# A change to a kernel

A Trainium2 kernel in Tile. Each change is traced through the code before it is run; then its result is given, and at the end why.

## The inputs

From the reference program:

~~~python
kernel_name = 'mk_prb_d1_jaxref_r2_d10c29'
_drawn_inputs = setup_inputs
def setup_inputs(seed: int=0):
    np.random.seed(seed)
    _w = jnp.asarray
    def _L0_attn_setup():
        import jax, jax.numpy as jnp
        import numpy as np
        B, S, D, H = (4, 1024, 512, 16)
        HD = D // H
        key = jax.random.key(seed)
        ks = jax.random.split(key, 5)
        s = 1.0 / np.sqrt(D)
        return {'x': jax.random.normal(ks[0], (B, S, D), dtype=jnp.float32), 'W_attn': jax.random.normal(ks[1], (D, 3 * D), dtype=jnp.float32) * s, 'b_attn': jnp.zeros((3 * D,), dtype=jnp.float32), 'W_proj': jax.random.normal(ks[2], (D, D), dtype=jnp.float32) * s, 'b_proj': jnp.zeros((D,), dtype=jnp.float32)}
    _L0_attn_in = _L0_attn_setup()
    def _L0_ffn_setup():
        import jax, jax.numpy as jnp
        import numpy as np
        BLOCK = 16
        _GRID = jnp.array([0.0, 0.5, 1.0, 1.5, 2.0, 3.0, 4.0, 6.0], dtype=jnp.float32)
        _MID = jnp.array([0.25, 0.75, 1.25, 1.75, 2.5, 3.5, 5.0], dtype=jnp.float32)
        def fp4_quant_dequant(x):
            shape = x.shape
            xb = x.reshape(shape[:-1] + (shape[-1] // BLOCK, BLOCK))
            scale = jnp.max(jnp.abs(xb), axis=-1, keepdims=True) / 6.0
            scale = jnp.maximum(scale, jnp.float32(1e-12))
            xn = xb / scale
            idx = jnp.searchsorted(_MID, jnp.abs(xn))
            q = _GRID[idx] * jnp.sign(xn) * scale
            return q.reshape(shape)
        def fp4_linear(x, w):
            xq = fp4_quant_dequant(x)
            wq = fp4_quant_dequant(w)
            return jnp.einsum('bsk,nk->bsn', xq, wq)
        key = jax.random.key(seed)
        k1, k2, k3, k4 = jax.random.split(key, 4)
        H, I = (512, 1408)
        x = jax.random.normal(k1, (4, 2048, H), dtype=jnp.float32)
        w_gate = jax.random.normal(k2, (I, H), dtype=jnp.float32) * 0.02
        w_up = jax.random.normal(k3, (I, H), dtype=jnp.float32) * 0.02
        w_down = jax.random.normal(k4, (H, I), dtype=jnp.float32) * 0.02
        return {'x': x, 'w_gate': w_gate, 'w_up': w_up, 'w_down': w_down}
    _L0_ffn_in = _L0_ffn_setup()
    _d = {'L0_attn_x': _L0_attn_in['x'], 'L0_attn_W_attn': _L0_attn_in['W_attn'], 'L0_attn_b_attn': _L0_attn_in['b_attn'], 'L0_attn_W_proj': _L0_attn_in['W_proj'], 'L0_attn_b_proj': _L0_attn_in['b_proj'], 'L0_ffn_w_gate': _L0_ffn_in['w_gate'], 'L0_ffn_w_up': _L0_ffn_in['w_up'], 'L0_ffn_w_down': _L0_ffn_in['w_down']}
    _x0 = _d['L0_attn_x']
    _d['L0_attn_x'] = jax.random.normal(jax.random.fold_in(jax.random.key(seed), 1), (8, 1024, 512), dtype=_x0.dtype)
    del _x0
    return _d
def setup_inputs(seed=0):
    import zlib
    import numpy as np
    out = dict(_drawn_inputs(seed))
    spreads = {'L0_attn_b_attn': (0.0, 0.1), 'L0_attn_b_proj': (0.0, 0.1)}
    factors = {}
    for name, (base, spread) in spreads.items():
        noise = np.random.default_rng([zlib.crc32(name.encode()), seed]).standard_normal(out[name].shape)
        drawn = base * np.exp(spread * noise) if base else spread * noise
        out[name] = jnp.asarray(drawn.astype(out[name].dtype))
    for name, factor in factors.items():
        out[name] = (out[name] * factor).astype(out[name].dtype)
    return out
~~~

## The kernel

This version passes the check below.

~~~python
import itertools
from contextlib import ExitStack
import concourse.bass as bass
import concourse.tile as tile
from concourse import mybir
from concourse.masks import make_causal_mask, make_identity
from concourse._compat import with_exitstack
F32 = mybir.dt.float32
F32R = mybir.dt.float32r
BF16 = mybir.dt.bfloat16
I32 = mybir.dt.int32
AF = mybir.ActivationFunctionType
ALU = mybir.AluOpType
AX = mybir.AxisListType
PSUM = bass.MemoryType.PSUM
DRAM = bass.MemoryType.DRAM
P = 128
HEADS = 16
BLOCK = 16
EPS = 1e-5
MASKED = -1e30
@with_exitstack
def kernel_body(
    ctx: ExitStack,
    tc: tile.TileContext,
    x: bass.AP,
    w_attn: bass.AP,
    b_attn: bass.AP,
    w_proj: bass.AP,
    b_proj: bass.AP,
    w_gate: bass.AP,
    w_up: bass.AP,
    w_down: bass.AP,
    out: bass.AP,
):
    nc = tc.nc
    B, S, D = x.shape
    I = w_gate.shape[0]
    HD = D // HEADS
    NC = D // P
    NI = I // P
    NT = S // P
    QT = 2
    QW = QT * P
    HPC = P // HD
    HU = 2
    NU = HEADS // HU
    assert NU == NT
    QG = 4
    W = QG * P
    VW = HD + 1
    AHEAD = 10
    LAG = 8
    SCALE = HD**-0.5
    CW = 4 * P
    chunks = [(c, min(CW, I - c)) for c in range(0, I, CW)]
    const = ctx.enter_context(tc.tile_pool(name="const", bufs=1))
    p1 = ctx.enter_context(tc.tile_pool(name="p1", bufs=1))
    p2 = ctx.enter_context(tc.tile_pool(name="p2", bufs=2))
    p3 = ctx.enter_context(tc.tile_pool(name="p3", bufs=3))
    p4 = ctx.enter_context(tc.tile_pool(name="p4", bufs=4))
    p5 = ctx.enter_context(tc.tile_pool(name="p5", bufs=5))
    p8 = ctx.enter_context(tc.tile_pool(name="p8", bufs=8))
    dram = ctx.enter_context(tc.tile_pool(name="dram", bufs=4, space=DRAM))
    ps_g = ctx.enter_context(tc.tile_pool(name="ps_g", bufs=6, space=PSUM))
    ps_a = ctx.enter_context(tc.tile_pool(name="ps_a", bufs=1, space=PSUM))
    ident = const.tile([P, P], F32, name="ident")
    make_identity(nc, ident)
    mask = const.tile([P, P], F32, name="mask")
    make_causal_mask(nc, mask, mask_val=MASKED)
    power = const.tile([P, 1], F32, name="power")
    nc.gpsimd.memset(power, -0.5)
    pick_f = p1.tile([P, HPC, P], F32, name="full")
    pick = const.tile([P, HPC, P], F32R, name="pick")
    nc.gpsimd.memset(pick_f, 0.0)
    for k in range(HPC):
        nc.gpsimd.memset(pick_f[k * HD : (k + 1) * HD, k, :], 1.0)
    nc.vector.tensor_copy(pick, pick_f)
    shifts = []
    for k in range(2):
        sh = const.tile([P, QG, P], F32, name=f"shift{k}")
        nc.gpsimd.memset(sh, 0.0)
        shifts.append(sh)
    v_out = const.tile([P, QT, HEADS // 2, VW], F32, name="v")
    nc.gpsimd.memset(v_out, 1.0)
    bqk = const.tile([P, 2, NC], F32, name="bqk")
    bv = const.tile([P, NC], F32, name="bv")
    bp = const.tile([P, D], F32, name="bp")
    wgT = const.tile([P, NC, I], F32, name="wgT")
    wuT = const.tile([P, NC, I], F32, name="wuT")
    wdT = const.tile([P, NI, D], F32, name="wdT")
    wa_in = w_attn.rearrange("(c p) f -> p c f", p=P)
    wp_in = w_proj.rearrange("(c p) f -> p c f", p=P)
    clock = [0.0]
    waiting_list = []
    class Later:
        def __init__(self, us, action):
            self.due, self.action = clock[0] + us, action
            waiting_list.append(self)
        def now(self):
            if self.action is not None:
                action, self.action = self.action, None
                action()
    def passed(us):
        clock[0] += us
        for entry in [e for e in waiting_list if e.due <= clock[0]]:
            waiting_list.remove(entry)
            entry.now()
    class Ring:
        def __init__(self, pool, name, src, count=None):
            self.pool, self.name, self.src, self.count = pool, name, src, count
            self.cols = itertools.cycle(range(0, src.shape[2], 2 * P))
            self.loaded = []
        def load(self):
            if self.count is not None:
                self.count -= 1
                if self.count < 0:
                    return
            col = next(self.cols)
            w = self.pool.tile([P, NC, 2 * P], F32, name=self.name)
            nc.sync.dma_start(out=w, in_=self.src[:, :, col : col + 2 * P])
            self.loaded.append(w)
        def take(self):
            return self.loaded.pop(0)
    ring_a = Ring(p2, "wa", wa_in, B * NT // QT * 3 * D // (2 * P))
    ring_p = Ring(p1, "wp", wp_in)
    def load_biases():
        nc.sync.dma_start(out=bv, in_=b_attn[2 * D : 3 * D].rearrange("(c p) -> p c", p=P))
        nc.sync.dma_start(out=bp, in_=b_proj.partition_broadcast(P))
        wide = p1.tile([P, NC, P], F32, name="xqT")
        nc.vector.tensor_copy(wide, bv.unsqueeze(2).broadcast_to([P, NC, P]))
        for half in range(2):
            wp = ring_p.take()
            pb = ps_g.tile([P, 2 * P], F32, name="g")
            for c in range(NC):
                nc.tensor.matmul(pb, lhsT=wide[:, c, :], rhs=wp[:, c, :], start=(c == 0), stop=(c == NC - 1))
            cols = slice(half * 2 * P, (half + 1) * 2 * P)
            nc.vector.tensor_tensor(bp[:, cols], pb, bp[:, cols], ALU.add)
            ring_p.load()
    def quantised(src, w, xs, spreader=None):
        nb = w // BLOCK
        blocks = lambda a: a.rearrange("p (n e) -> p n e", e=BLOCK)
        spread = lambda a: a.unsqueeze(2).broadcast_to([P, nb, BLOCK])
        scale = p4.tile([P, CW // BLOCK], F32, name="scale")[:, :nb]
        inv = p4.tile([P, CW // BLOCK], F32, name="inv")[:, :nb]
        nc.vector.tensor_reduce(scale, blocks(src), AX.X, ALU.max, apply_absolute_value=True)
        nc.vector.tensor_scalar(scale, scale, 1.0 / 6.0, 1e-12, ALU.mult, ALU.max)
        nc.vector.reciprocal(inv, scale)
        nc.vector.tensor_scalar_mul(inv, inv, 1.0 - 2.0**-24)
        step = p2.tile([P, CW], F32, name="step")[:, :w]
        spreader = spreader or nc.vector
        spreader.tensor_tensor(blocks(xs), blocks(src), spread(inv), ALU.mult)
        nc.vector.tensor_scalar(
            step.bitcast(I32), xs.bitcast(I32), 0x7F800000, None, ALU.bitwise_and
        )
        nc.vector.tensor_scalar(step, step, 1.0, 1.5 * 2.0**22, ALU.max, ALU.mult)
        nc.vector.tensor_tensor(xs, xs, step, ALU.add)
        nc.vector.tensor_tensor(xs, xs, step, ALU.subtract)
        spreader.tensor_tensor(blocks(xs), blocks(xs), spread(scale), ALU.mult)
        return xs
    def transposed(dst, src, n, engine):
        pt = ps_g.tile([P, 512], F32, name="g")
        for i in range(n):
            nc.tensor.transpose(pt[:, i * P : (i + 1) * P], src[:, i * P : (i + 1) * P], ident)
        engine(dst, pt[:, : n * P].rearrange("p (n e) -> p n e", e=P))
    def weights_quantised():
        pieces = []
        for src, dst in ((w_gate, wgT), (w_up, wuT), (w_down, wdT)):
            rows, cols = src.shape
            for r in range(0, rows, P):
                for c in range(0, cols, CW):
                    pieces.append((src, dst, r, c, min(CW, cols - c)))
        def load(src, dst, r, c, w):
            raw = p3.tile([P, CW], F32, name="hid")[:, :w]
            nc.sync.dma_start(out=raw, in_=src[r : r + P, c : c + w])
            return raw
        loaded = [load(*piece) for piece in pieces[:2]]
        done = []
        for k, piece in enumerate(pieces):
            if k + 2 < len(pieces):
                loaded.append(load(*pieces[k + 2]))
            raw = loaded.pop(0)
            done.append((piece, quantised(raw, piece[4], raw, nc.gpsimd)))
            yield 0.0
            if k > 0 or k == len(pieces) - 1:
                for (_, dst, r, c, w), wq in done[: 2 if k == len(pieces) - 1 else 1]:
                    transposed(dst[:, c // P : (c + w) // P, r : r + P], wq, w // P, nc.scalar.copy)
                done.pop(0)
            yield 0.5
    def load_tokens(tl):
        tl.xt = p2.tile([P, D], F32, name="xt")
        nc.sync.dma_start(out=tl.xt, in_=x[tl.b, tl.t * P : (tl.t + 1) * P, :])
    def normed(tl):
        xt = tl.xt
        stats = p4.tile([P, 6], F32, name="stats")
        mv = p4.tile([P, 2], F32, name="mv")
        rstd = p4.tile([P, 1], F32, name="rstd")
        nc.vector.bn_stats(stats, xt)
        nc.vector.bn_aggr(mv, stats)
        nc.vector.tensor_scalar_add(rstd, mv[:, 1:2], EPS)
        nc.gpsimd.tensor_tensor(rstd, rstd, power, ALU.pow)
        nc.vector.tensor_scalar(xt, xt, mv[:, 0:1], rstd, ALU.subtract, ALU.mult)
        if tl.n >= NT:
            tl.xs = quantised(xt, D, p1.tile([P, CW], F32, name="xs"))
    def prepare(tl):
        i = tl.t % QT
        if i == 0:
            tl.batch.xnT = p1.tile([P, NC, QW], F32, name="xnT")
        transposed(tl.batch.xnT[:, :, i * P : (i + 1) * P], tl.xt, NC, nc.scalar.copy)
        yield 0.5
        if tl.n >= NT:
            yield from keep_quantised(tl, tl.xs)
        if tl.n + 2 < N:
            load_tokens(tiles[tl.n + 2])
        if tl.n + 1 < N:
            normed(tiles[tl.n + 1])
        if i == QT - 1:
            yield from project(tl.batch, tl.t // QT)
    def prepare_late(tl):
        xt = p3.tile([P, D], F32, name="res")
        nc.sync.dma_start(out=xt, in_=x[tl.b, tl.t * P : (tl.t + 1) * P, :])
        tl.xt = xt
        yield 0.5
        normed(tl)
        xq = quantised(tl.xt, D, tl.xt)
        yield 2.0
        yield from keep_quantised(tl, xq)
    kept = []
    stored = []
    def settle(entries):
        while entries:
            entries.pop().now()
    def keep_quantised(tl, xq):
        settle(kept)
        xqT = p1.tile([P, NC, P], F32, name="xqT")
        transposed(xqT, xq, NC, nc.scalar.copy)
        tl.xq = dram.tile([P, NC, P], F32, name="xq_kept", bufs=AHEAD + LAG + 4)
        kept.append(Later(2.0, lambda: nc.sync.dma_start(out=tl.xq, in_=xqT)))
        yield 0.5
    def project(batch, g):
        xnT = batch.xnT
        for s in range(2):
            for f in range(0, NC, 2):
                wa = ring_a.take()
                pq = ps_g.tile([P, 2, QW], F32, name="g")
                for j in range(2):
                    for c in range(NC):
                        nc.tensor.matmul(
                            pq[:, j, :],
                            lhsT=wa[:, c, j * P : (j + 1) * P],
                            rhs=xnT[:, c, :],
                            start=(c == 0),
                            stop=(c == NC - 1),
                        )
                ring_a.load()
                settle(stored)
                full = p1.tile([P, 2, QW], F32, name="full")
                for j in range(2):
                    nc.scalar.activation(
                        full[:, j, :],
                        pq[:, j, :],
                        AF.Identity,
                        bias=bqk[:, s, f + j : f + j + 1],
                        scale=SCALE if s == 0 else 1.0,
                    )
                high = p1.tile([P, 2, QW], F32R, name="high")
                low = p1.tile([P, 2, QW], F32R, name="low")
                nc.vector.tensor_copy(high, full)
                nc.vector.tensor_tensor(low, full, high.bitcast(F32), ALU.subtract)
                def store(s=s, f=f, high=high, low=low):
                    for piece, part in ((0, high), (1, low)):
                        nc.sync.dma_start(
                            out=batch.qk[s, piece, f : f + 2, :, g * QW : (g + 1) * QW].rearrange("f p t -> p f t"),
                            in_=part.bitcast(F32),
                        )
                stored.append(Later(4.0, store))
                yield 3.4
        for f in range(0, NC, 2):
            wa = ring_a.take()
            pv = ps_g.tile([P, QT, 2 * P], F32, name="g")
            for i in range(QT):
                for c in range(NC):
                    nc.tensor.matmul(
                        pv[:, i, :],
                        lhsT=xnT[:, c, i * P : (i + 1) * P],
                        rhs=wa[:, c, :],
                        start=(c == 0),
                        stop=(c == NC - 1),
                    )
            ring_a.load()
            settle(stored)
            nc.scalar.copy(v_out[:, :, :, :HD], pv.rearrange("p i (h d) -> p i h d", d=HD))
            def store(h0=f * HPC):
                nc.sync.dma_start(
                    out=batch.v[g * QT : (g + 1) * QT, :, h0 : h0 + HEADS // 2, :].rearrange("t p h e -> p t h e"),
                    in_=v_out,
                )
            stored.append(Later(3.0, store))
            yield 3.4
    def load_half(un, h):
        f, r0 = un.u * HU // HPC, un.u * HU % HPC
        for name, s, pieces, lst in (("qs", 0, (0, 0, 1, 1), un.qs), ("ks", 1, (0, 1, 0, 1), un.ks)):
            tl = p5.tile([P, HU, W], F32R, name=name)
            for g, piece in enumerate(pieces):
                nc.sync.dma_start(
                    out=tl.bitcast(F32)[g * HD : (g + 1) * HD],
                    in_=un.batch.qk[s, piece, f, r0 * HD : (r0 + HU) * HD, h * W : (h + 1) * W].rearrange(
                        "(r d) t -> d r t", d=HD
                    ),
                )
            lst.append(tl)
    def load_values(un):
        for h in range(2):
            v = p4.tile([P, QG, HU, VW], F32, name="vs")
            nc.sync.dma_start(
                out=v,
                in_=un.batch.v[h * QG : (h + 1) * QG, :, un.u * HU : (un.u + 1) * HU, :].rearrange("t p h e -> p t h e"),
            )
            un.vs.append(v)
    def maxima(un):
        NK = NT * HU
        neg = p2.tile([P, NK], F32, name="neg")
        more = p2.tile([P, NK // 2], F32, name="more")
        for t in range(NT):
            Q, i = t // QG, t % QG
            for r in range(HU):
                k = t * HU + r
                for h in range(Q + 1):
                    n = W if h < Q else (i + 1) * P
                    sc = ps_g.tile([P, W], F32, name="g")
                    nc.tensor.matmul(
                        sc[:, :n],
                        lhsT=un.qs[Q][:, r, i * P : (i + 1) * P],
                        rhs=un.ks[h][:, r, :n],
                        start=True,
                        stop=True,
                    )
                    if h == Q:
                        nc.vector.tensor_tensor(sc[:, n - P : n], sc[:, n - P : n], mask, ALU.add)
                    dst = neg[:, k : k + 1] if h == 0 else more[:, k - NK // 2 : k - NK // 2 + 1]
                    nc.vector.tensor_reduce(dst, sc[:, :n], AX.X, ALU.max, negate=True)
                    yield n * 0.00044
        nc.vector.tensor_tensor(neg[:, NK // 2 :], neg[:, NK // 2 :], more, ALU.min)
        high = p2.tile([P, NK], F32R, name="neg_high")
        nc.vector.tensor_copy(high, neg)
        sh = shifts[un.n % 2]
        parts = sh.rearrange("p i (q r e) -> p q i r e", q=2, e=HD)
        as_parts = lambda a: a.rearrange("p (q i r) -> p q i r", q=2, r=HU)
        for q in range(2):
            nc.vector.tensor_copy(parts[:, q, :, :, 0], as_parts(high.bitcast(F32))[:, q])
            nc.vector.tensor_tensor(
                parts[:, q, :, :, 1], as_parts(neg)[:, q], as_parts(high.bitcast(F32))[:, q], ALU.subtract
            )
        yield 0.6
        pt = ps_g.tile([P, W], F32, name="g")
        for i in range(QG):
            nc.tensor.transpose(pt[:, i * P : (i + 1) * P], sh[:, i, :], ident)
        un.shT = p2.tile([P, W], F32R, name="shT")
        nc.scalar.copy(un.shT, pt)
        yield 0.5
    def weigh(un):
        f, r0 = un.u * HU // HPC, un.u * HU % HPC
        for Q in range(2):
            y = ps_a.tile([P, W], F32, name="y")
            last = (Q + 1) * QG - 1
            waiting = []
            def weighted():
                spent = 0.35
                for j, r, pr, q0 in waiting:
                    h, jj = j // QG, j % QG
                    nc.tensor.matmul(
                        y[r * 2 * HD : r * 2 * HD + VW, q0:],
                        lhsT=un.vs[h][:, jj, r, :],
                        rhs=pr[:, q0:],
                        start=(j == 0),
                        stop=(j == last),
                        skip_group_check=True,
                    )
                    spent += (W - q0) * 0.00088
                return spent
            for j in range(last + 1):
                h, jj = j // QG, j % QG
                q0 = jj * P if h == Q else 0
                fresh = []
                for r in range(HU):
                    w = ps_g.tile([P, W], F32, name="g")
                    nc.tensor.matmul(
                        w[:, q0:], lhsT=pick[:, Q * HU + r, :], rhs=un.shT[:, q0:], start=True, stop=False
                    )
                    nc.tensor.matmul(
                        w[:, q0:],
                        lhsT=un.ks[h][:, r, jj * P : (jj + 1) * P],
                        rhs=un.qs[Q][:, r, q0:],
                        start=False,
                        stop=True,
                    )
                    pr = p8.tile([P, W], F32, name="pr")
                    nc.scalar.activation(pr[:, q0:], w[:, q0:], AF.Exp)
                    if h == Q:
                        nc.gpsimd.affine_select(
                            out=pr[:, q0 : q0 + P],
                            in_=pr[:, q0 : q0 + P],
                            compare_op=ALU.is_ge,
                            fill=0.0,
                            base=0,
                            pattern=[[1, P]],
                            channel_multiplier=-1,
                        )
                    fresh.append((j, r, pr, q0))
                yield (W - q0) * 0.00044 * 4
                if j % 2 == 1 and waiting:
                    yield weighted()
                    waiting = []
                waiting += fresh
            yield weighted()
            yu = p2.tile([P, W], F32, name="yu")
            for r in range(HU):
                nc.scalar.copy(yu[r * 2 * HD : r * 2 * HD + VW, :], y[r * 2 * HD : r * 2 * HD + VW, :])
            def store(Q=Q, yu=yu):
                for r in range(HU):
                    rows = (r0 + r) * HD
                    nc.sync.dma_start(
                        out=un.batch.y[f, rows : rows + HD, Q * W : (Q + 1) * W],
                        in_=yu[r * 2 * HD : r * 2 * HD + HD, :],
                    )
                    nc.sync.dma_start(
                        out=un.batch.sums[un.u, r : r + 1, Q * W : (Q + 1) * W],
                        in_=yu[r * 2 * HD + HD : r * 2 * HD + VW, :],
                    )
                if Q == 1:
                    Later(8.0, invert)
            Later(4.0, store)
            yield 0.0
        def invert():
            flat = HU * S // P
            over = lambda a: a.rearrange("r (p e) -> (r p) e", e=flat)
            z = p2.tile([P, flat], F32, name="z")
            nc.sync.dma_start(out=z, in_=over(un.batch.sums[un.u]))
            nc.vector.reciprocal(z, z)
            Later(12.0, lambda: nc.sync.dma_start(out=over(un.batch.inverses[un.u]), in_=z))
    def load(tl):
        tl.xqT = p3.tile([P, NC, P], F32, name="xqT_in")
        nc.sync.dma_start(out=tl.xqT, in_=tl.xq)
    def network(tiles):
        def turn(job):
            job.hqT = p2.tile([P, CW // P, P], F32, name="hqT")
            transposed(job.hqT[:, : job.w // P, :], job.hq, job.w // P, nc.scalar.copy)
            yield 0.5
        def down(job):
            tl = job.tl
            if job.i0 == 0:
                tl.acc = ps_a.tile([P, D], F32, name="acc")
                tl.xr = p3.tile([P, D], F32, name="res")
                nc.sync.dma_start(out=tl.xr, in_=x[tl.b, tl.t * P : (tl.t + 1) * P, :])
                nc.gpsimd.tensor_tensor(tl.xr, tl.xr, bp, ALU.add)
            for j in range(job.w // P):
                i = job.i0 // P + j
                nc.tensor.matmul(
                    tl.acc, lhsT=job.hqT[:, j, :], rhs=wdT[:, i, :], start=(i == 0), stop=(i == NI - 1)
                )
                if j % 2 == 1 or j == job.w // P - 1:
                    yield 0.86 * (j % 2 + 1)
            if i == NI - 1:
                xr = tl.xr
                nc.vector.tensor_tensor(xr, tl.acc, xr, ALU.add)
                tl.part = dram.tile([P, D], F32, name="part_kept", bufs=NT + 8)
                tl.stored = Later(8.0, lambda: nc.sync.dma_start(out=tl.part, in_=xr))
            yield 0.1
        def product(job, wT):
            job.g = ps_g.tile([P, CW], F32, name="g")
            for c in range(NC):
                nc.tensor.matmul(
                    job.g[:, : job.w],
                    lhsT=job.tl.xqT[:, c, :],
                    rhs=wT[:, c, job.i0 : job.i0 + job.w],
                    start=(c == 0),
                    stop=(c == NC - 1),
                )
                if c % 2 == 1:
                    yield 1.7 * job.w / CW
        def gated(job):
            job.hid = p3.tile([P, CW], F32, name="hid")[:, : job.w]
            nc.scalar.activation(job.hid, job.g[:, : job.w], AF.Silu)
        def hidden(job):
            nc.vector.tensor_tensor(job.hid, job.hid, job.g[:, : job.w], ALU.mult)
            job.hq = quantised(job.hid, job.w, job.hid)
        def jobs():
            for tl, following in zip(tiles, tiles[1:] + [None]):
                if following is not None:
                    Later(4.0, lambda following=following: load(following))
                for i0, w in chunks:
                    yield Job(tl, i0, w)
        stream = jobs()
        older = []
        while True:
            pair = [job for job in (next(stream, None), next(stream, None)) if job is not None]
            if not pair and not older:
                return
            for job in pair:
                yield from product(job, wgT)
            for job in pair:
                gated(job)
            if older:
                yield from down(older[0])
            for k, job in enumerate(pair):
                yield from product(job, wuT)
                hidden(job)
                if k == 0 and older[1:]:
                    yield from turn(older[1])
            if older[1:]:
                if not pair:
                    yield from turn(older[1])
                yield from down(older[1])
            if pair:
                yield 0.5
                yield from turn(pair[0])
            older = pair
    resident = []
    def finish(tl):
        t = tl.t
        def load_part():
            tl.stored.now()
            part = p3.tile([P, D], F32, name="res")
            nc.sync.dma_start(out=part, in_=tl.part)
            return part
        yT = p1.tile([P, NC, P], F32, name="yT")
        nc.sync.dma_start(out=yT, in_=tl.batch.y[:, :, t * P : (t + 1) * P].rearrange("f p t -> p f t"))
        inv = p1.tile([P, NC, P], F32, name="inv_y")
        for r in range(HPC):
            nc.sync.dma_start(
                out=inv[r * HD : (r + 1) * HD],
                in_=tl.batch.inverses.rearrange("u h t -> (u h) t")
                .rearrange("(f r) t -> r f t", r=HPC)[r, :, t * P : (t + 1) * P]
                .partition_broadcast(HD),
            )
        nc.vector.tensor_tensor(yT, yT, inv, ALU.mult)
        yield 3.0
        part = load_part() if tl.part is not None else None
        for half in range(2):
            po = ps_g.tile([P, 2 * P], F32, name="g")
            cols = slice(half * 2 * P, (half + 1) * 2 * P)
            wp = resident[half] if resident else ring_p.take()
            for c in range(NC):
                nc.tensor.matmul(po, lhsT=yT[:, c, :], rhs=wp[:, c, :], start=(c == 0), stop=(c == NC - 1))
            if not resident:
                ring_p.load()
            if part is None:
                part = load_part()
            nc.vector.tensor_tensor(part[:, cols], po, part[:, cols], ALU.add)
            yield 1.7
        Later(6.0, lambda: nc.sync.dma_start(out=out[tl.b, t * P : (t + 1) * P, :], in_=part))
    class Batch:
        def __init__(self):
            self.qk = dram.tile([2, 2, NC, P, S], F32, name="qk_kept")
            self.v = dram.tile([NT, P, HEADS, VW], F32, name="v_kept")
            self.y = dram.tile([NC, P, S], F32, name="y_kept")
            self.sums = dram.tile([NU, HU, S], F32, name="sums_kept")
            self.inverses = dram.tile([NU, HU, S], F32, name="inv_kept")
    class Job:
        def __init__(self, tl, i0, w):
            self.tl, self.i0, self.w = tl, i0, w
    class Tile:
        def __init__(self, n):
            self.n, self.b, self.t = n, n // NT, n % NT
            self.part = None
    class Unit:
        def __init__(self, n):
            self.n, self.b, self.u = n, n // NU, n % NU
            self.qs, self.ks, self.vs = [], [], []
    def run(step):
        for cost in step:
            passed(cost)
    def merge(streams):
        live = [[0.0, total, step] for step, total in streams]
        while live:
            s = min(live, key=lambda s: s[0] / s[1])
            try:
                cost = next(s[2])
                s[0] += cost
                passed(cost)
            except StopIteration:
                live.remove(s)
    def up_to(step, total, over=[0.0]):
        total += over[0]
        spent = 0.0
        while spent < total:
            cost = next(step, None)
            if cost is None:
                return
            spent += cost
            yield cost
        over[0] = total - spent
    N = B * NT
    tiles = [Tile(n) for n in range(N)]
    units = [Unit(n) for n in range(N)]
    batches = []
    def begin(n):
        tl = tiles[n]
        if tl.t == 0:
            batches.append(Batch())
        tl.batch = batches[tl.b]
        return prepare(tl)
    with tc.manual_schedule(
        engines={mybir.EngineType.PE, mybir.EngineType.Activation, mybir.EngineType.SP}
    ):
        load_tokens(tiles[0])
        load_tokens(tiles[1])
        nc.sync.dma_start(out=bqk, in_=b_attn[0 : 2 * D].rearrange("(s c p) -> p s c", p=P, c=NC))
        nc.vector.tensor_scalar_mul(bqk[:, 0, :], bqk[:, 0, :], SCALE)
        ring_a.load()
        ring_a.load()
        normed(tiles[0])
        PIECES = sum((w.shape[0] // P) * -(-w.shape[1] // CW) for w in (w_gate, w_up, w_down))
        EARLY = PIECES // 2
        weights_steps = weights_quantised()
        head = itertools.chain(*[begin(n) for n in range(NT)])
        merge([(head, 10.7 * NT), (up_to(weights_steps, EARLY * 0.5, [0.0]), EARLY * 0.5)])
        for un in units:
            un.batch = None
        for n in range(3):
            units[n].batch = batches[0]
        ring_p.load()
        for n, h in ((0, 0), (0, 1), (1, 0)):
            load_half(units[n], h)
        load_values(units[0])
        net = network(tiles)
        TILE = sum(2 * 3.4 * w / CW + w / P * 0.86 + 0.85 for _, w in chunks)
        def first_maxima():
            yield 3.0
            yield from maxima(units[0])
        merge([(itertools.chain(begin(NT), begin(NT + 1)), 22.0), (first_maxima(), 8.0)])
        load_biases()
        late = [0.01]
        for n in range(N):
            if n == N - AHEAD + 1:
                for half in range(2):
                    wp = p2.tile([P, NC, 2 * P], F32, name="wa")
                    nc.sync.dma_start(out=wp, in_=wp_in[:, :, half * 2 * P : (half + 1) * 2 * P])
                    resident.append(wp)
            streams = []
            if n + 2 < N:
                units[n + 2].batch = batches[units[n + 2].b]
            def loads(n=n):
                if n + 1 < N:
                    load_half(units[n + 1], 1)
                if n + 2 < N:
                    load_half(units[n + 2], 0)
                if n + 1 < N:
                    load_values(units[n + 1])
            Later(1.0, loads)
            if n + AHEAD < N:
                streams.append((begin(n + AHEAD), 21.5 if n % QT == QT - 1 else 4.0))
            if n >= LAG + 2:
                streams.append((finish(tiles[n - LAG - 2]), 6.4))
            streams.append((weigh(units[n]), 19.0))
            if n >= LAG:
                streams.append((up_to(net, TILE), TILE))
            else:
                part = (PIECES - EARLY) / LAG * 0.5
                streams.append((up_to(weights_steps, part, late), part))
                if n == LAG - 1:
                    Later(20.0, lambda: load(tiles[0]))
                for tl in tiles[n * NT // LAG : (n + 1) * NT // LAG]:
                    streams.append((prepare_late(tl), 1.5))
            if n + 1 < N:
                streams.append((maxima(units[n + 1]), 6.5))
            merge(streams)
        for n in range(N, N + LAG):
            some = [finish(tiles[m]) for m in ([n - LAG - 2] if n == N else []) + [n - LAG - 1]]
            merge([(up_to(net, TILE), TILE), (itertools.chain(*some), 6.4 * len(some))])
        end = finish(tiles[N - 1])
        passed(next(end))
        run(net)
        run(end)
        passed(100.0)
_INS = [
    "L0_attn_x",
    "L0_attn_W_attn",
    "L0_attn_b_attn",
    "L0_attn_W_proj",
    "L0_attn_b_proj",
    "L0_ffn_w_gate",
    "L0_ffn_w_up",
    "L0_ffn_w_down",
]
_OUTS = [((8, 1024, 512), "float32")]
def kernel(**inputs):
    import numpy as _np
    import concourse.bacc as _bacc
    import concourse.tile as _tile
    from concourse import mybir as _mybir
    from concourse.bass_utils import run_bass_kernel_spmd as _run
    nc = _bacc.Bacc("TRN2", target_bir_lowering=False, num_devices=1)
    arrays, args = {}, []
    for name in _INS:
        a = _np.ascontiguousarray(inputs[name])
        arrays[f"in_{name}_dram"] = a
        args.append(nc.dram_tensor(f"in_{name}_dram", a.shape, _mybir.dt.from_np(a.dtype), kind="ExternalInput").ap())
    for i, (shape, dtype) in enumerate(_OUTS):
        dt = _mybir.dt.from_np(_np.dtype(dtype))
        args.append(nc.dram_tensor(f"out_{i}_dram", shape, dt, kind="ExternalOutput").ap())
    with _tile.TileContext(nc) as tc:
        kernel_body(tc, *args)
    r = _run(nc, [arrays], core_ids=[0])
    got = tuple(r.results[0][f"out_{i}_dram"] for i in range(len(_OUTS)))
    return got[0]
~~~

## The check

Each version is built for the chip and then run in the instruction-level simulator with its race detector on. The run must end, and the outputs must be finite and agree with the reference within bounds. A version can fail by a data race, a semaphore race, a deadlock, NaN or inf, wrong values, a read of memory that it has not written, or a refusal by the build. The simulator fills memory that was never written with NaN and refuses most reads of bytes that still belong to an earlier tile. Tile gives a tile its slot at its first write; tiles of one tag take their slots in the order in which the code first writes them, while other ready work may be reordered; a deadlock over slots is found when the kernel is built.

## Change 1, to the kernel above

~~~diff
--- before.py
+++ after.py
@@ -48,7 +48,6 @@
     assert NU == NT
     QG = 4
     W = QG * P
-    VW = HD + 1
     AHEAD = 10
     LAG = 8
     SCALE = HD**-0.5
@@ -76,13 +75,15 @@
     for k in range(HPC):
         nc.gpsimd.memset(pick_f[k * HD : (k + 1) * HD, k, :], 1.0)
     nc.vector.tensor_copy(pick, pick_f)
+    ones = const.tile([P, HD], F32, name="ones")
+    nc.gpsimd.memset(ones, 1.0)
+    zeros = p1.tile([P, W], F32, name="high")
+    nc.gpsimd.memset(zeros, 0.0)
     shifts = []
     for k in range(2):
-        sh = const.tile([P, QG, P], F32, name=f"shift{k}")
-        nc.gpsimd.memset(sh, 0.0)
+        sh = const.tile([P, W], F32R, name=f"shT{k}")
+        nc.vector.tensor_copy(sh, zeros)
         shifts.append(sh)
-    v_out = const.tile([P, QT, HEADS // 2, VW], F32, name="v")
-    nc.gpsimd.memset(v_out, 1.0)
     bqk = const.tile([P, 2, NC], F32, name="bqk")
     bv = const.tile([P, NC], F32, name="bv")
     bp = const.tile([P, D], F32, name="bp")
@@ -147,7 +148,7 @@
         nc.vector.tensor_scalar(scale, scale, 1.0 / 6.0, 1e-12, ALU.mult, ALU.max)
         nc.vector.reciprocal(inv, scale)
         nc.vector.tensor_scalar_mul(inv, inv, 1.0 - 2.0**-24)
-        step = p2.tile([P, CW], F32, name="step")[:, :w]
+        step = p1.tile([P, CW], F32, name="step")[:, :w]
         spreader = spreader or nc.vector
         spreader.tensor_tensor(blocks(xs), blocks(src), spread(inv), ALU.mult)
         nc.vector.tensor_scalar(
@@ -264,7 +265,7 @@
                         scale=SCALE if s == 0 else 1.0,
                     )
                 high = p1.tile([P, 2, QW], F32R, name="high")
-                low = p1.tile([P, 2, QW], F32R, name="low")
+                low = full.bitcast(F32R)
                 nc.vector.tensor_copy(high, full)
                 nc.vector.tensor_tensor(low, full, high.bitcast(F32), ALU.subtract)
                 def store(s=s, f=f, high=high, low=low):
@@ -289,11 +290,11 @@
                     )
             ring_a.load()
             settle(stored)
-            nc.scalar.copy(v_out[:, :, :, :HD], pv.rearrange("p i (h d) -> p i h d", d=HD))
-            def store(h0=f * HPC):
+            v_out = p1.tile([P, QT, 2 * P], F32, name="full")
+            nc.scalar.copy(v_out, pv)
+            def store(f=f, v_out=v_out):
                 nc.sync.dma_start(
-                    out=batch.v[g * QT : (g + 1) * QT, :, h0 : h0 + HEADS // 2, :].rearrange("t p h e -> p t h e"),
-                    in_=v_out,
+                    out=batch.v[g * QT : (g + 1) * QT, :, f * P : (f + 2) * P].rearrange("t p e -> p t e"), in_=v_out
                 )
             stored.append(Later(3.0, store))
             yield 3.4
@@ -311,20 +312,19 @@
             lst.append(tl)
     def load_values(un):
         for h in range(2):
-            v = p4.tile([P, QG, HU, VW], F32, name="vs")
+            v = p4.tile([P, QG, HU * HD], F32, name="vs")
+            cols = slice(un.u * HU * HD, (un.u + 1) * HU * HD)
             nc.sync.dma_start(
-                out=v,
-                in_=un.batch.v[h * QG : (h + 1) * QG, :, un.u * HU : (un.u + 1) * HU, :].rearrange("t p h e -> p t h e"),
+                out=v, in_=un.batch.v[h * QG : (h + 1) * QG, :, cols].rearrange("t p e -> p t e")
             )
             un.vs.append(v)
     def maxima(un):
-        NK = NT * HU
-        neg = p2.tile([P, NK], F32, name="neg")
-        more = p2.tile([P, NK // 2], F32, name="more")
+        NK = QG * HU
+        neg = p2.tile([P, 3, NK], F32, name="neg")
         for t in range(NT):
             Q, i = t // QG, t % QG
             for r in range(HU):
-                k = t * HU + r
+                k = i * HU + r
                 for h in range(Q + 1):
                     n = W if h < Q else (i + 1) * P
                     sc = ps_g.tile([P, W], F32, name="g")
@@ -337,46 +337,64 @@
                     )
                     if h == Q:
                         nc.vector.tensor_tensor(sc[:, n - P : n], sc[:, n - P : n], mask, ALU.add)
-                    dst = neg[:, k : k + 1] if h == 0 else more[:, k - NK // 2 : k - NK // 2 + 1]
-                    nc.vector.tensor_reduce(dst, sc[:, :n], AX.X, ALU.max, negate=True)
+                    nc.vector.tensor_reduce(neg[:, Q + h, k : k + 1], sc[:, :n], AX.X, ALU.max, negate=True)
                     yield n * 0.00044
-        nc.vector.tensor_tensor(neg[:, NK // 2 :], neg[:, NK // 2 :], more, ALU.min)
-        high = p2.tile([P, NK], F32R, name="neg_high")
-        nc.vector.tensor_copy(high, neg)
-        sh = shifts[un.n % 2]
-        parts = sh.rearrange("p i (q r e) -> p q i r e", q=2, e=HD)
-        as_parts = lambda a: a.rearrange("p (q i r) -> p q i r", q=2, r=HU)
+        nc.vector.tensor_tensor(neg[:, 1, :], neg[:, 1, :], neg[:, 2, :], ALU.min)
+        high = p2.tile([P, 2, NK], F32R, name="neg_high")
+        stat = p2.tile([P, 2, 2, HU, QG], F32, name="stat")
+        by_head = lambda a: a.rearrange("p (i r) -> p r i", r=HU)
+        nc.vector.tensor_copy(high, neg[:, :2, :])
         for q in range(2):
-            nc.vector.tensor_copy(parts[:, q, :, :, 0], as_parts(high.bitcast(F32))[:, q])
-            nc.vector.tensor_tensor(
-                parts[:, q, :, :, 1], as_parts(neg)[:, q], as_parts(high.bitcast(F32))[:, q], ALU.subtract
-            )
+            nc.vector.tensor_copy(stat[:, 0, q], by_head(high.bitcast(F32)[:, q, :]))
+            nc.vector.tensor_tensor(stat[:, 1, q], by_head(neg[:, q, :]), stat[:, 0, q], ALU.subtract)
         yield 0.6
+        rows = 2 * 2 * NK
         pt = ps_g.tile([P, W], F32, name="g")
-        for i in range(QG):
-            nc.tensor.transpose(pt[:, i * P : (i + 1) * P], sh[:, i, :], ident)
-        un.shT = p2.tile([P, W], F32R, name="shT")
-        nc.scalar.copy(un.shT, pt)
-        yield 0.5
+        nc.tensor.transpose(pt[:rows, :P], stat.rearrange("p e q r i -> p (e q r i)"), ident)
+        statT = p2.tile([rows, P], F32, name="statT")
+        nc.scalar.copy(statT, pt[:rows, :P])
+        yield 0.3
+        def store():
+            un.shift = dram.tile([2, 2, HU, W], F32, name="shift_kept")
+            nc.sync.dma_start(out=un.shift.rearrange("e q r (i p) -> (e q r i) p", p=P), in_=statT)
+            Later(2.5, load)
+        def load():
+            un.shT = shifts[un.n % 2]
+            for q in range(2):
+                for r in range(HU):
+                    row = (q * HU + r) * HD
+                    nc.sync.dma_start(out=un.shT.bitcast(F32)[row : row + 2, :], in_=un.shift[:, q, r, :])
+        Later(2.0, store)
     def weigh(un):
         f, r0 = un.u * HU // HPC, un.u * HU % HPC
         for Q in range(2):
             y = ps_a.tile([P, W], F32, name="y")
             last = (Q + 1) * QG - 1
             waiting = []
+            sums = [p1.tile([P, W], F32, name=f"sum{r}") for r in range(HU)]
+            def summed(group):
+                for r in range(HU):
+                    prs = [(pr, q0) for _, s, pr, q0 in group if s == r]
+                    if group[0][0] == 0:
+                        nc.gpsimd.tensor_tensor(sums[r], prs[0][0], prs[1][0], ALU.add)
+                    else:
+                        for pr, q0 in prs:
+                            nc.gpsimd.tensor_tensor(sums[r][:, q0:], sums[r][:, q0:], pr[:, q0:], ALU.add)
             def weighted():
                 spent = 0.35
                 for j, r, pr, q0 in waiting:
                     h, jj = j // QG, j % QG
+                    row = (j % 2 * HU + r) * HD
                     nc.tensor.matmul(
-                        y[r * 2 * HD : r * 2 * HD + VW, q0:],
-                        lhsT=un.vs[h][:, jj, r, :],
+                        y[row : row + HD, q0:],
+                        lhsT=un.vs[h][:, jj, r * HD : (r + 1) * HD],
                         rhs=pr[:, q0:],
-                        start=(j == 0),
-                        stop=(j == last),
+                        start=(j < 2),
+                        stop=(j >= last - 1),
                         skip_group_check=True,
+                        tile_position=(0, row),
                     )
-                    spent += (W - q0) * 0.00088
+                    spent += (W - q0) * 0.00044
                 return spent
             for j in range(last + 1):
                 h, jj = j // QG, j % QG
@@ -406,38 +424,56 @@
                             pattern=[[1, P]],
                             channel_multiplier=-1,
                         )
-                    fresh.append((j, r, pr, q0))
+                    if j == 1 and q0 > 0:
+                        nc.gpsimd.memset(pr[:, :q0], 0.0)
+                    fresh.append((j, r, pr, 0 if j < 2 else q0))
                 yield (W - q0) * 0.00044 * 4
-                if j % 2 == 1 and waiting:
+                if j % 2 == 0 and waiting:
                     yield weighted()
                     waiting = []
                 waiting += fresh
-            yield weighted()
+                if j % 2 == 1:
+                    summed(waiting)
+            yield 0.8
+            spent = weighted()
+            z = ps_g.tile([P, W // 2], F32, name="g")
+            for r in range(HU):
+                for half in range(2):
+                    row = (r * 2 + half) * HD
+                    nc.tensor.matmul(
+                        z[row : row + HD, :],
+                        lhsT=ones,
+                        rhs=sums[r][:, half * W // 2 : (half + 1) * W // 2],
+                        start=True,
+                        stop=True,
+                        skip_group_check=True,
+                        tile_position=(0, row),
+                    )
+            yield spent + 0.45
             yu = p2.tile([P, W], F32, name="yu")
-            for r in range(HU):
-                nc.scalar.copy(yu[r * 2 * HD : r * 2 * HD + VW, :], y[r * 2 * HD : r * 2 * HD + VW, :])
-            def store(Q=Q, yu=yu):
-                for r in range(HU):
-                    rows = (r0 + r) * HD
+            nc.scalar.copy(yu, y)
+            zs = p2.tile([P, W // 2], F32, name="zs")
+            nc.scalar.copy(zs, z)
+            def store(Q=Q, yu=yu, zs=zs):
+                rows = slice(r0 * HD, (r0 + HU) * HD)
+                for part in range(2):
                     nc.sync.dma_start(
-                        out=un.batch.y[f, rows : rows + HD, Q * W : (Q + 1) * W],
-                        in_=yu[r * 2 * HD : r * 2 * HD + HD, :],
+                        out=un.batch.y[part, f, rows, Q * W : (Q + 1) * W],
+                        in_=yu[part * HU * HD : (part + 1) * HU * HD, :],
                     )
-                    nc.sync.dma_start(
-                        out=un.batch.sums[un.u, r : r + 1, Q * W : (Q + 1) * W],
-                        in_=yu[r * 2 * HD + HD : r * 2 * HD + VW, :],
-                    )
+                for g in range(2 * HU):
+                    nc.sync.dma_start(out=un.batch.sums[un.u, Q, g : g + 1, :], in_=zs[g * HD : g * HD + 1, :])
                 if Q == 1:
                     Later(8.0, invert)
             Later(4.0, store)
             yield 0.0
         def invert():
             flat = HU * S // P
-            over = lambda a: a.rearrange("r (p e) -> (r p) e", e=flat)
             z = p2.tile([P, flat], F32, name="z")
-            nc.sync.dma_start(out=z, in_=over(un.batch.sums[un.u]))
+            nc.sync.dma_start(out=z, in_=un.batch.sums[un.u].rearrange("q g (p e) -> (q g p) e", e=flat))
             nc.vector.reciprocal(z, z)
-            Later(12.0, lambda: nc.sync.dma_start(out=over(un.batch.inverses[un.u]), in_=z))
+            inverses = un.batch.inverses[un.u].rearrange("q r (p e) -> (q r p) e", e=flat)
+            Later(12.0, lambda: nc.sync.dma_start(out=inverses, in_=z))
     def load(tl):
         tl.xqT = p3.tile([P, NC, P], F32, name="xqT_in")
         nc.sync.dma_start(out=tl.xqT, in_=tl.xq)
@@ -523,16 +559,21 @@
             part = p3.tile([P, D], F32, name="res")
             nc.sync.dma_start(out=part, in_=tl.part)
             return part
-        yT = p1.tile([P, NC, P], F32, name="yT")
-        nc.sync.dma_start(out=yT, in_=tl.batch.y[:, :, t * P : (t + 1) * P].rearrange("f p t -> p f t"))
+        cols = slice(t * P, (t + 1) * P)
+        parts = []
+        for part in range(2):
+            yT = p1.tile([P, NC, P], F32, name=f"yT{part}")
+            nc.sync.dma_start(out=yT, in_=tl.batch.y[part, :, :, cols].rearrange("f p t -> p f t"))
+            parts.append(yT)
+        yT, more = parts
         inv = p1.tile([P, NC, P], F32, name="inv_y")
+        heads = tl.batch.inverses.rearrange("(f u) q r t -> q u r f t", u=HPC // HU)
         for r in range(HPC):
             nc.sync.dma_start(
                 out=inv[r * HD : (r + 1) * HD],
-                in_=tl.batch.inverses.rearrange("u h t -> (u h) t")
-                .rearrange("(f r) t -> r f t", r=HPC)[r, :, t * P : (t + 1) * P]
-                .partition_broadcast(HD),
+                in_=heads[t // QG, r // HU, r % HU, :, t % QG * P : (t % QG + 1) * P].partition_broadcast(HD),
             )
+        nc.vector.tensor_tensor(yT, yT, more, ALU.add)
         nc.vector.tensor_tensor(yT, yT, inv, ALU.mult)
         yield 3.0
         part = load_part() if tl.part is not None else None
@@ -552,10 +593,10 @@
     class Batch:
         def __init__(self):
             self.qk = dram.tile([2, 2, NC, P, S], F32, name="qk_kept")
-            self.v = dram.tile([NT, P, HEADS, VW], F32, name="v_kept")
-            self.y = dram.tile([NC, P, S], F32, name="y_kept")
-            self.sums = dram.tile([NU, HU, S], F32, name="sums_kept")
-            self.inverses = dram.tile([NU, HU, S], F32, name="inv_kept")
+            self.v = dram.tile([NT, P, D], F32, name="v_kept")
+            self.y = dram.tile([2, NC, P, S], F32, name="y_kept")
+            self.sums = dram.tile([NU, 2, 2 * HU, W // 2], F32, name="sums_kept")
+            self.inverses = dram.tile([NU, 2, HU, W], F32, name="inv_kept")
     class Job:
         def __init__(self, tl, i0, w):
             self.tl, self.i0, self.w = tl, i0, w
@@ -566,7 +607,7 @@
     class Unit:
         def __init__(self, n):
             self.n, self.b, self.u = n, n // NU, n % NU
-            self.qs, self.ks, self.vs = [], [], []
+            self.qs, self.ks, self.vs, self.shT = [], [], [], None
     def run(step):
         for cost in step:
             passed(cost)
@@ -638,6 +679,8 @@
                     nc.sync.dma_start(out=wp, in_=wp_in[:, :, half * 2 * P : (half + 1) * 2 * P])
                     resident.append(wp)
             streams = []
+            while units[n].shT is None:
+                passed(0.5)
             if n + 2 < N:
                 units[n + 2].batch = batches[units[n + 2].b]
             def loads(n=n):
@@ -652,7 +695,7 @@
                 streams.append((begin(n + AHEAD), 21.5 if n % QT == QT - 1 else 4.0))
             if n >= LAG + 2:
                 streams.append((finish(tiles[n - LAG - 2]), 6.4))
-            streams.append((weigh(units[n]), 19.0))
+            streams.append((weigh(units[n]), 18.0))
             if n >= LAG:
                 streams.append((up_to(net, TILE), TILE))
             else:
@@ -663,7 +706,7 @@
                 for tl in tiles[n * NT // LAG : (n + 1) * NT // LAG]:
                     streams.append((prepare_late(tl), 1.5))
             if n + 1 < N:
-                streams.append((maxima(units[n + 1]), 6.5))
+                streams.append((maxima(units[n + 1]), 7.0))
             merge(streams)
         for n in range(N, N + LAG):
             some = [finish(tiles[m]) for m in ([n - LAG - 2] if n == N else []) + [n - LAG - 1]]
~~~

### Trace

1. The hunks in order:
- `VW` goes.
- `ones`, `zeros` (tag `high`) and two const F32R `shT{k}` come. `v_out` and the F32 shift tiles go.
- `step` moves to one buffer.
- `low` becomes `full.bitcast(F32R)`.
- V uses tag `full`, and `batch.v` is [NT,P,D]. `vs` is [P,4,64].
- `maxima` uses `neg` [P,3,8], `stat`, `statT`, a DRAM `shift_kept`, and delayed `store`/`load`.
- `weigh` gets `sums`, four-quadrant `y`, `z` in a `g` bank, and `zs`.
- `invert` and `finish` get new indices, and the batch tiles get new shapes.
- A `while units[n].shT is None` loop is added, and two stream weights change.

2. Does any use of `VW` remain? Every former use (`v_out`, `vs`, the `y` rows, `sums`, `Batch`) is rewritten in the diff. None remains.

3. `zeros` is [128,512] F32, 2048 bytes, the same as `high` [128,2,256]. GpSimd writes it, VectorE copies it into both `shT{k}`, and the first `project` takes the slot afterwards. All 128 partitions of both shift tiles are therefore written.

4. Is `low` over `full` safe? `tensor_copy(high, full)` reads `full` first. Then `tensor_tensor(low, full, high…)` reads and writes each element at the same address. The store reads it up to 4.0 later, and the next `full` comes only after `settle(stored)`, which also stands before the V tile. `v_out` [128,2,256] is again 2048 bytes. The captured `v_out` and `f` are defaults, so later trips do not change them.

5. V indices: f=0 writes columns 0:256 and f=2 writes 256:512, so all of D is stored. Unit u reads columns 64u to 64u+63, and head r uses `r * HD : (r + 1) * HD`. This matches head 2u+r.

6. `maxima` slots: Q=0 writes row 0; Q=1 writes rows 1 (h=0) and 2 (h=1), with k = 2i+r from 0 to 7. All 24 values are written before the `min`. `stat` has order e,q,r,i, and `by_head` turns (i r) into r i. The flat view has 32 columns. The transpose gives [32,128] from [128,32] with `ident`, legal for TensorE into PSUM. `statT` copies exactly the 32 written rows.

7. The DRAM view `(e q r i) p` has 2·2·2·4 = 32 rows of 128, the same order as `statT`. `load` writes rows 0:2, 32:34, 64:66 and 96:98 with [2,512] high and low parts. `pick` sums 32 rows of a group, of which 30 hold the initial zeros. Index Q*HU+r gives the same group. Is the low part unrounded for F32R? It is the residue left after rounding to F32R, so few bits remain. Any tiny error would also be shared by numerator and `sums`, so it cancels.

8. Could `weigh` read a shift before it is written? `shT` is set only in `load`, beside its DMAs, and the `while` advances the clock until then. `maxima(n)` ended in the previous merge, or for n=0 in the merge with `first_maxima()` before the loop, so its Later entry exists and fires after 2.0, then 2.5. The loop ends. Unit n+1 writes the other const tile, and unit n+2's write comes after `weigh(n)` in code, with Tile ordering it. The inner `load` and `store` names are local to `maxima`; `network` still sees the outer `load(tl)`.

9. `weigh`, Q=0, last=3. At j=0 `waiting` holds two entries. At j=1, q0=128: columns 128: come from Exp and columns 0:128 from the memset. The entry carries 0, and `summed` makes `sums[r]` = pr0+pr1 over all 512 columns. At j=2 the four older entries are multiplied, then the list restarts. At j=3 `summed` adds columns 256: and 384:. The last `weighted()` takes j=2 and 3. For Q=1 the j=1 tile has q0=0 and needs no memset; j=6 and 7 add from 256 and 384. Every pr enters once.

10. Accumulation: even j go to rows 0 and 32, odd j to rows 64 and 96. `start=(j < 2)` opens each quadrant once at full width; `stop` covers the last even and odd j. Would one start clear another group's bits? The Trainium skill's PSUM page says the clear covers the bank only on the written quadrants, so the four groups are independent. M=32 fits each column tile, and `tile_position=(0, row)` equals the output start, as the TensorE page demands. Concurrent column tiles of one bank touch disjoint partitions.

11. pr slots: at most eight are live, at j=3. By j=4 the matmuls and additions of j=0 and 1 are already issued, so the first reused slot is released by earlier code. `sum0` and `sum1` have one buffer each; Q=1's first write follows the z matmuls of Q=0 in code. No slot needs something issued later.

12. `z` [128,256] F32 is half a bank. Rows (2r+half)*32 cover 0, 32, 64 and 96, all written, so `nc.scalar.copy(zs, z)` reads nothing stale. The copy of `y` likewise covers 128 written rows. `ones` is [128,32], set at the start. `yu` and `zs` are stored 4.0 later, before their third allocation, which is more than a whole Q later.

13. Are the sums unpacked right? DRAM order is q, (r half), 256, linearly the same as q, r, 512. `invert` reads 2·4·16 = 128 rows of 16 and writes 2·2·32 = 128 rows of 16. In `finish`, (f u) splits unit 2f+u, and `heads[t // QG, r // HU, r % HU, :, …]` gives head 4f+2u+r%2 at the tile's columns. That is [4,128], broadcast to 32 partitions.

14. `batch.y[part, f, rows, …]` receives 64 rows, two heads by 32, for each parity. `finish` adds both parts before multiplying by `inv`. `cols` is rebound only after these reads, and `part` becomes the residual tile before the output lambda uses it. The inverses are issued about 24 clock units after the last unit of a batch; the first finish of a batch is two further units later, or one full `TILE` of about 31 later for the last batch.

15. `step` in one buffer: its last reader, the subtract, precedes the next call's first write in code, both on VectorE. Pure serialization, no cycle.

16. Space, bytes per partition. Removed: `shT` 4096, `v_out` 2112, `step` 2048, `low` 2048, `vs` 128, `more` 64. Added: sums 4096, `zs` 2048, second `yT` 2048, `statT` 1024, `stat` 256, `ones` 128, `neg` 64. That is 10496 against 9664, so the total shrinks. PSUM stays at 6+2 banks.

17. The riskiest new access is the DMA-filled shift tile read by the F32R matmul. The `while units[n].shT is None` line together with Tile's dependency on the const tile closes it. Next is j=1's widened tile, closed by the memset. No fault was found, so the forecast is a pass. The remaining doubt is the builder's treatment of column tiles and F32R by DMA.

Verdict before the run: it passes the check (chance of passing: 88 in 100).

### Result

The version passed the check. It also gave the right result on a Trainium2 chip.

## Why change 1 passed

A near version read memory that it had not written, or went out of bounds:

~~~text
RuntimeError: Attempt to read data for sbuf tensor sum0_1419 (id: 254) accessed memory that's uninitialized
~~~

From that version to this one:

~~~diff
--- before.py
+++ after.py
@@ -429,5 +429,5 @@
                     fresh.append((j, r, pr, 0 if j < 2 else q0))
                 yield (W - q0) * 0.00044 * 4
-                if j % 2 == 1 and waiting:
+                if j % 2 == 0 and waiting:
                     yield weighted()
                     waiting = []
~~~

The fragile point is how the row sums are started. Nothing clears `sum0` or `sum1`. Their first write is `tensor_tensor(sums[r], prs[0][0], prs[1][0], ALU.add)`, and it runs only if `group[0][0] == 0`.

Here `if j % 2 == 0 and waiting:` empties the list at j=2, 4, 6. At j=1 `waiting` therefore holds j=0 and j=1 for both heads. `summed` finds j=0 first and writes all 512 columns from two tiles. For Q=0 the j=1 tile starts at column 128, so `nc.gpsimd.memset(pr[:, :q0], 0.0)` fills the other 128.

The near version tests `j % 2 == 1`. At j=1 it multiplies and drops the j=0 entries, adds `fresh`, and calls `summed` with j=1 alone. The `else` branch then reads `sums[r][:, q0:]` before any write. The message names `sum0_1419` as uninitialized, the tile of r=0, which is read first. j=0 would also never enter the sum.

The deciding rule comes from the check and the message: no read of unwritten memory. That the parity decides it follows from the code.

The trace in hindsight. The forecast was right. Step 9 decided it: it ran j=0 to 3, found four entries at j=1 and a full-width first write of `sums[r]`. Step 17 ranks the shift tile and the memset as riskiest and leaves out the flush parity that the near version broke.

Step 11 is false in "at most eight are live, at j=3". In code order six tiles still await a reader at j=2, before `weighted()`; at j=3 only the four of j=2 and 3 do. Its conclusion about slots stands.

Step 17 left open column tiles and F32R data brought by DMA. The build, the simulator and the chip run accept both.

To carry over. When a list is flushed and also reduced on a parity of the loop index, run the first two trips and list its entries at each call, checking that the branch which first writes the accumulator is taken before any branch that reads it.
